# Layer 0 fast path: larger dense super-tiles, evenly divided counting pieces, deferred evacuation of the last window sums, and a different way of clearing the count table

A Trainium2 kernel in raw Bass, reviewed for correctness before it was run.

## The reference

~~~python
import numpy as np
import jax
import jax.numpy as jnp
def _softmax(x, axis=-1):
    return jax.nn.softmax(x, axis=axis)
def _gelu(x):
    return jax.nn.gelu(x, approximate=True)
def _silu(x):
    return jax.nn.silu(x)
def _sigmoid(x):
    return jax.nn.sigmoid(x)
def _layernorm(x, axis=-1, eps=1e-05):
    m = jnp.mean(x, axis=axis, keepdims=True)
    v = jnp.var(x, axis=axis, keepdims=True)
    return (x - m) / jnp.sqrt(v + eps)
def _scatter_add(tgt, idx, src, axis=0):
    return tgt.at[idx].add(src)
def _segment_sum(src, seg, n):
    return jax.ops.segment_sum(src, seg, n)
kernel_name = 'mk_gnn_preln_d2_gnn_r8_a77a34'
def setup_inputs(seed: int=0):
    np.random.seed(seed)
    _w = jnp.asarray
    def _rec_inputs():
        import jax
        import jax.numpy as jnp
        _gk = jax.random.key(seed)
        x = -0.000202 + 1 * jax.random.normal(jax.random.fold_in(_gk, 1), (12500, 64), jnp.float32)
        _s = jax.random.randint(jax.random.fold_in(_gk, 2), (200000,), 0, 12500, jnp.int32)
        _d = jax.random.randint(jax.random.fold_in(_gk, 3), (200000,), 0, 12500, jnp.int32)
        _loop = jnp.arange(12500, dtype=jnp.int32)
        src = jnp.concatenate([_s, _d, _loop])
        dst = jnp.concatenate([_d, _s, _loop])
        _o = jnp.argsort(dst, stable=True)
        src = src[_o]
        dst = dst[_o]
        edge_attr_16 = 0.000254156 + 0.999948 * jax.random.normal(jax.random.fold_in(_gk, 11), (412500, 16), jnp.float32)
        return (x, src, dst, edge_attr_16)
    x, src, dst, edge_attr_16 = _rec_inputs()
    def _L0_gnn_setup():
        import jax, jax.numpy as jnp
        import numpy as np
        N = 12500
        E = 200000
        D_IN = 64
        D_OUT = 64
        key = jax.random.key(seed)
        k1, k2, k3 = jax.random.split(key, 3)
        x = jax.random.normal(k1, (N, D_IN), dtype=jnp.float32)
        edge_index = jax.random.randint(k2, (2, E), 0, N, dtype=jnp.int32)
        W = jax.random.normal(k3, (D_IN, D_OUT), dtype=jnp.float32) * (1.0 / np.sqrt(D_IN))
        b = jnp.zeros((D_OUT,), dtype=jnp.float32)
        return {'x': x, 'edge_index': edge_index, 'W': W, 'b': b}
    _L0_gnn_all = _L0_gnn_setup()
    _L0_gnn_in = {k: v for k, v in _L0_gnn_all.items() if k in ('W', 'b')}
    del _L0_gnn_all
    def _L1_gnn_setup():
        import jax, jax.numpy as jnp
        import numpy as np
        N, E = (6250, 100000)
        NODE_DIM, EDGE_DIM, HEADS = (64, 16, 4)
        C = NODE_DIM // HEADS
        NEG_SLOPE = 0.2
        BN_EPS = 1e-05
        key = jax.random.key(seed)
        ks = jax.random.split(key, 12)
        glorot = lambda k, shape: jax.random.normal(k, shape, jnp.float32) * np.sqrt(2.0 / (shape[0] + shape[-1]))
        return {'x': jax.random.normal(ks[0], (N, NODE_DIM), jnp.float32), 'edge_index': jax.random.randint(ks[1], (2, E), 0, N, jnp.int32), 'edge_attr': jax.random.normal(ks[2], (E, EDGE_DIM), jnp.float32), 'W_l': glorot(ks[3], (NODE_DIM, HEADS * C)), 'b_l': jnp.zeros((HEADS * C,), jnp.float32), 'W_r': glorot(ks[4], (NODE_DIM, HEADS * C)), 'b_r': jnp.zeros((HEADS * C,), jnp.float32), 'W_e': glorot(ks[5], (EDGE_DIM, HEADS * C)), 'att': glorot(ks[6], (HEADS, C)), 'bias': jnp.zeros((HEADS * C,), jnp.float32), 'gamma': jnp.ones((NODE_DIM,), jnp.float32), 'beta': jnp.zeros((NODE_DIM,), jnp.float32)}
    _L1_gnn_all = _L1_gnn_setup()
    _L1_gnn_in = {k: v for k, v in _L1_gnn_all.items() if k in ('W_l', 'b_l', 'W_r', 'b_r', 'W_e', 'att', 'bias', 'gamma', 'beta')}
    del _L1_gnn_all
    return {'x': x, 'src': src, 'dst': dst, 'edge_attr_16': edge_attr_16, 'L0_gnn_W': _L0_gnn_in['W'], 'L0_gnn_b': _L0_gnn_in['b'], 'L1_gnn_W_l': _L1_gnn_in['W_l'], 'L1_gnn_b_l': _L1_gnn_in['b_l'], 'L1_gnn_W_r': _L1_gnn_in['W_r'], 'L1_gnn_b_r': _L1_gnn_in['b_r'], 'L1_gnn_W_e': _L1_gnn_in['W_e'], 'L1_gnn_att': _L1_gnn_in['att'], 'L1_gnn_bias': _L1_gnn_in['bias'], 'L1_gnn_gamma': _L1_gnn_in['gamma'], 'L1_gnn_beta': _L1_gnn_in['beta']}
def reference(x, src, dst, edge_attr_16, L0_gnn_W, L0_gnn_b, L1_gnn_W_l, L1_gnn_b_l, L1_gnn_W_r, L1_gnn_b_r, L1_gnn_W_e, L1_gnn_att, L1_gnn_bias, L1_gnn_gamma, L1_gnn_beta):
    import jax
    import jax.numpy as jnp
    def _L0_gnn_ref(x, edge_index, W, b):
        import jax, jax.numpy as jnp
        import numpy as np
        N = 12500
        E = 200000
        D_IN = 64
        D_OUT = 64
        loop = jnp.arange(N, dtype=edge_index.dtype)
        row = jnp.concatenate([edge_index[0], loop])
        col = jnp.concatenate([edge_index[1], loop])
        ew = jnp.ones(row.shape[0], dtype=x.dtype)
        deg = jax.ops.segment_sum(ew, col, num_segments=N)
        dinv = jnp.where(deg > 0, jax.lax.rsqrt(deg), 0.0)
        norm = dinv[row] * dinv[col]
        h = x @ W
        msg = h[row] * norm[:, None]
        out = jax.ops.segment_sum(msg, col, num_segments=N)
        return out + b
    def _L1_gnn_ref(x, edge_index, edge_attr, W_l, b_l, W_r, b_r, W_e, att, bias, gamma, beta):
        import jax, jax.numpy as jnp
        import numpy as np
        N, E = (6250, 100000)
        NODE_DIM, EDGE_DIM, HEADS = (64, 16, 4)
        C = NODE_DIM // HEADS
        NEG_SLOPE = 0.2
        BN_EPS = 1e-05
        src, dst = (edge_index[0], edge_index[1])
        n = x.shape[0]
        xl = (x @ W_l + b_l).reshape(n, HEADS, C)
        xr = (x @ W_r + b_r).reshape(n, HEADS, C)
        e = (edge_attr @ W_e).reshape(-1, HEADS, C)
        g = jax.nn.leaky_relu(xl[src] + xr[dst] + e, NEG_SLOPE)
        logits = jnp.einsum('ehc,hc->eh', g, att)
        amax = jax.ops.segment_max(logits, dst, num_segments=n)
        ex = jnp.exp(logits - amax[dst])
        denom = jax.ops.segment_sum(ex, dst, num_segments=n)
        alpha = ex / (denom[dst] + 1e-16)
        msg = xl[src] * alpha[..., None]
        out = jax.ops.segment_sum(msg, dst, num_segments=n).reshape(n, HEADS * C) + bias
        mean = out.mean(axis=0)
        var = out.var(axis=0)
        out = (out - mean) * jax.lax.rsqrt(var + BN_EPS) * gamma + beta
        return jax.nn.gelu(out + x, approximate=False)
    edge_index = jnp.stack([src, dst])
    h = jnp.maximum(_layernorm(x, axis=-1), 0.0)
    x = x + _L0_gnn_ref(h, edge_index, L0_gnn_W, L0_gnn_b)
    h = jnp.maximum(_layernorm(x, axis=-1), 0.0)
    x = x + _L1_gnn_ref(h, edge_index, edge_attr_16, L1_gnn_W_l, L1_gnn_b_l, L1_gnn_W_r, L1_gnn_b_r, L1_gnn_W_e, L1_gnn_att, L1_gnn_bias, L1_gnn_gamma, L1_gnn_beta)
    return x
_drawn_inputs = setup_inputs
def setup_inputs(seed=0):
    import zlib
    import numpy as np
    out = dict(_drawn_inputs(seed))
    spreads = {'L0_gnn_b': (0.0, 0.1),
     'L1_gnn_b_l': (0.0, 0.487),
     'L1_gnn_b_r': (0.0, 0.423),
     'L1_gnn_bias': (0.0, 0.8),
     'L1_gnn_gamma': (1.0, 0.2),
     'L1_gnn_beta': (0.0, 0.1)}
    factors = {}
    for name, (base, spread) in spreads.items():
        noise = np.random.default_rng([zlib.crc32(name.encode()), seed]).standard_normal(out[name].shape)
        drawn = base * np.exp(spread * noise) if base else spread * noise
        out[name] = jnp.asarray(drawn.astype(out[name].dtype))
    for name, factor in factors.items():
        out[name] = (out[name] * factor).astype(out[name].dtype)
    return out
~~~

## The kernel before

This version passed the check below.

Parts that the change does not touch are left out, as marked.

~~~python
import concourse.bass as bass
from concourse import mybir
from contextlib import ExitStack
F32 = mybir.dt.float32
BF16 = mybir.dt.bfloat16
I32 = mybir.dt.int32
I16 = mybir.dt.int16
ALU = mybir.AluOpType
ACT = mybir.ActivationFunctionType
AX = mybir.AxisListType
ENG = mybir.EngineType
N = 12500
E = 412500
C = 64
H = 4
HC = C // H
ED = 16
T = 128
GT = 8
SLOTS = 4
GE = GT * T
BODIES = -(-E // (SLOTS * GE))
GROUPS = BODIES * SLOTS
BLK = -(-(GROUPS * GT) // T)
TILES = BLK * T
NP, NJ = 125, 100
JC = 4
CHUNKS = NJ // JC
NW = N + T
CD = C + H
BIG = 1.0e38
SLOPE = 0.2
LN_EPS = 1e-5
BN_EPS = 1e-5
DEN_EPS = 1e-16
PARTS = 5
JP = NJ // PARTS
JE = 10
ENDS = NJ // JE
REAL = -(-E // T)
SLOTS0 = 3
FG = 2 * SLOTS0
K = 29
DW = 6
PIECES = [range(k, min(k + 8, K)) for k in range(0, K, 8)]
HI = -(-N // T)
FAST = -(-REAL // (FG * GT + K))
DENSE0 = FAST * FG * GT
DENSE = FAST * K
assert DENSE0 + DENSE <= TILES
def gnn_kernel(nc, x, src_cols, dst_rows, dst_cols, first_dst, last_dst, edge_rows, w0, b0, w_l, b_l, w_r, b_r, w_e,
               att, bias, gamma, beta, out):
    ctx = ExitStack()
    with ctx:
        def sb(name, shape, dt=F32):
            return ctx.enter_context(nc.sbuf_tensor(name, shape, dt))
        def pb(name, shape, dt=F32):
            return ctx.enter_context(nc.psum_tensor(name, shape, dt))
        def sem(name):
            return ctx.enter_context(nc.semaphore(name))
        def dram(name, shape, dt=F32):
            return nc.dram_tensor(name, shape, dt, kind="Internal").ap()
        loc_rows = dram("loc_rows", [TILES, T], BF16)
        start_rows = dram("start_rows", [TILES, H, T], BF16)
        agg_table = dram("agg_table", [N, C])
        xl_table = dram("xl_table", [N, C])
        xr_table = dram("xr_table", [NW, 3, C], BF16)
        xs = sb("xs", [NP, NJ * C])
        hs_all = sb("hs", [T, NJ * C])
        hs = hs_all[0:NP, :]
        arena = sb("arena", [T, NW])
        acc0 = arena[0:C, :]
        acc1 = arena[0:CD, :]
        loc = sb("loc", [T, TILES], BF16)
        lastm = sb("lastm", [T, TILES], BF16)
        alone = sb("alone", [CD, TILES], BF16)
        open_ = sb("open_", [CD, TILES], BF16)
        cont = open_[0:H, :]
# ... lines 79 to 81 left out
        chain = by_tiles[0:H, :]
        base_row = by_tiles[C:C + 1, :].bitcast(I16)
        sizes = dict(g=SLOTS * GT * C, oh=2 * GE, xrw=SLOTS * GT * 3 * C // 2, oht=GE, msg=2 * GT * CD,
                     lr=GT * C, locr=SLOTS * GE // 2, ea=SLOTS * T, start=SLOTS * (T + 2) // 2)
        RING = SLOTS * GT * C + 2 * GE + HI * 3 * C // 2
# ... lines 87 to 89 left out
        for key, size in sizes.items():
            offs[key] = at
            at += size
        def piece(key):
            return ring[:, offs[key]:offs[key] + sizes[key]]
        gbuf = piece("g").rearrange("p (s t c) -> p s t c", s=SLOTS, t=GT)
        xrw = piece("xrw").bitcast(BF16).rearrange("p (s t k c) -> p s t k c", s=SLOTS, t=GT, k=3)
        oht = piece("oht").bitcast(BF16).rearrange("p (b e) -> p b e", b=2)
        oh = piece("oh").rearrange("p (b t n) -> p b t n", b=2, t=GT)
        msg = piece("msg").rearrange("p (b t c) -> p b t c", b=2, t=GT)
        lr = piece("lr")
        locr = piece("locr").bitcast(BF16).rearrange("p (s e) -> p s e", s=SLOTS)
        eat = piece("ea").rearrange("p (s e) -> p s e", s=SLOTS)
        start = piece("start").bitcast(BF16).rearrange("p (s e) -> p s e", s=SLOTS)
        idx = sb("idx", [T, SLOTS, GT], I32)
        lg = sb("lg", [T, GT * H])
# ... lines 106 to 122 left out
        counts = hs_all[:, 0:T * HI // 2].bitcast(BF16)
        counts_w = hs_all[:, 0:T * HI // 2]
        lo_hot = hs_all[:, T * HI // 2:T * HI // 2 + T].bitcast(BF16).rearrange("p (b l) -> p b l", b=2)
        key_hot = small[:, :].bitcast(BF16).rearrange("p (b k) -> p b k", b=2)
# ... lines 127 to 250 left out
        xsum_set, stage_in, split_a, split_v, acc_zero = (
            sem("xsum_set"), sem("stage_in"), sem("split_a"), sem("split_v"), sem("acc_zero"))
        src_in, low_set, keys_set, hot_set, built, zeroed, zeroed_v, added, kept = (
            sem("src_in"), sem("low_set"), sem("keys_set"), sem("hot_set"), sem("built"), sem("zeroed"), sem("zeroed_v"), sem("added"), sem("kept"))
        dense_made, part_set, half_set, dsum_set, dsum_t, dense_set = (
            sem("dense_made"), sem("part_set"), sem("half_set"), sem("dsum_set"), sem("dsum_t"), sem("dense_set"))
# ... lines 257 to 274 left out
        N_CONST = 14
        N_W = 10 + GT
        COUNTS = -(-(NJ + 1) // GT)
        def wait(eng, s, value):
            if not isinstance(value, int) or value > 0:
                eng.wait_ge(s, value)
        def each_body(eng, body):
# ... lines 282 to 285 left out
        def behind(i, s, lag):
            g = i * SLOTS + s - lag
            if isinstance(i, int) and not 0 <= g < GROUPS:
                return None
            return g, (s - lag) % SLOTS, i + (s - lag) // SLOTS
        def chunks_of(q):
            return range(q * JP // JC, (q + 1) * JP // JC) if 0 <= q < PARTS else ()
        def in_registers(engine, row, start, count, largest):
            return nc.values_load_multi_w_load_instructions(
                row[0:1, bass.ds(start, count)], engines=[engine], min_val=0, max_val=largest,
                skip_runtime_bounds_check_because="dst holds node numbers, and the flag bounds the rest")[1]
        def tile_bases(engine, g):
            return in_registers(engine, base_row, g * GT, GT, N)
        def either(eng, engine, fast, general):
            eng.wait_ge(flags_set, 1)
            allowed = nc.values_load_multi_w_load_instructions(
                flag_i[0:1, 0:1], engines=[engine], min_val=0, max_val=1,
                skip_runtime_bounds_check_because="the flag is 0 or 1")[1][0]
            with eng.If(allowed == 1):
                fast()
# ... lines 306 to 318 left out
        def _(sp):
# ... lines 320 to 364 left out
            for b in range(2):
                sp.wait_ge(lr_out[b], 32 * len(range(b, CHUNKS, 2)))
            def layer1(i):
                for s in range(SLOTS):
                    g = i * SLOTS + s
                    wait(sp, gathered[1][s], i * (16 * GT))
                    if isinstance(i, int) and i == 0:
                        sp.wait_ge(gather_done, 1)
                    sp.dma_start(idx[:, s, :], src_cols[:, bass.ds(g * GT, GT)]).then_inc(idx_in[1][s], 16)
                    bases = tile_bases(ENG.SP, g)
                    wait(sp, g_made, g - SLOTS + 1)
                    wait(sp, segmax_set, g - SLOTS + 1)
# ... lines 377 to 381 left out
                    for t in range(GT):
                        sp.dma_start(xrw[:, s, t], xr_table[bass.ds(bases[t], T)]).then_inc(xrw_in[s], 16)
            each_body(sp, layer1)
            for q in range(PARTS):
# ... lines 386 to 390 left out
        def _(pool):
# ... lines 392 to 407 left out
            for k in range(COUNTS):
                wait(pool, counted, k - 1)
                for t in range(min(GT, NJ + 1 - k * GT)):
                    j = k * GT + t
                    g.indirect_dma_start(out=found[:, k % 2, t, :], out_offset=None, in_=dst_rows,
# ... lines 413 to 425 left out
            pool.wait_ge(counted, COUNTS)
            either(pool, ENG.Pool,
                   lambda: fast_bodies(pool, lambda i: [gather0(i * FG + s, s % SLOTS0, rounds(i, s), SLOTS0) for s in range(FG)]),
                   lambda: each_body(pool, lambda i: [gather0(i * SLOTS + s, s, i + 1, SLOTS) for s in range(SLOTS)]))
            for b in range(2):
                pool.wait_ge(lr_out[b], 32 * len(range(b, CHUNKS, 2)))
            each_body(pool, lambda i: [gather(1, i * SLOTS + s, s, i + 1, xl_table, (lr_out[0], 32 * len(range(0, CHUNKS, 2))),
                                              msg_set) for s in range(SLOTS)])
        @block.vector
        def _(dve):
# ... lines 436 to 474 left out
            dve.wait_ge(rows_ps, 1)
            link(v.tensor_scalar(rowblk[:], ps_g[0:NP, 0, 0:NJ + 1], -1.0, 0.0, ALU.add, ALU.max))
            v.tensor_copy(rowidx[:], rowblk[:]).then_inc(rows_set, 1)
            def count(k):
                n = min(GT, NJ + 1 - k * GT)
                at = slice(k * GT, k * GT + n)
                dve.wait_ge(found_in[k % 2], sum(16 * min(GT, NJ + 1 - r * GT) for r in range(k % 2, k + 1, 2)))
                wait(dve, counted, k)
                link(v.tensor_tensor(less[:, 0:n, :], found[:, k % 2, 0:n, :],
# ... lines 484 to 501 left out
            v.scalar_tensor_tensor(hs3, hs3, 0.0, rstd[:].unsqueeze(2).to_broadcast([NP, NJ, C]),
                                   ALU.max, ALU.mult).then_inc(h_set, 1)
            count(3)
            dve.wait_ge(dstt_in, 16)
# ... lines 506 to 508 left out
            count(4)
            v.tensor_copy(base_row, first_all[C:C + 1, :])
            v.tensor_tensor(blocks(loc_b), blocks(dst_f), base.unsqueeze(2).to_broadcast([T, BLK, T]),
                            ALU.subtract).then_inc(loc_set, 1)
# ... lines 513 to 522 left out
            supers = first_all[:, DENSE0:DENSE0 + DENSE].rearrange("p (b k) -> p b k", k=K)
            v.tensor_reduce(flag[:, 0:1], equal_all[0:1, DENSE0:DENSE0 + DENSE], AX.X, ALU.max)
            v.tensor_reduce(flag[:, 1:2], equal_all[0:1, DENSE0:REAL - 1], AX.X, ALU.min)
            link(v.tensor_tensor(mean[0:1, 0:FAST], supers[0:1, :, K - 1], supers[0:1, :, 0], ALU.subtract))
            link(v.tensor_reduce(flag[:, 2:3], mean[0:1, 0:FAST], AX.X, ALU.max))
            count(7)
            v.tensor_scalar(flag[:, 0:1], flag[:, 0:1], float(DW - 1), None, ALU.is_le)
            v.tensor_scalar(flag[:, 1:2], flag[:, 1:2], 1.0, None, ALU.is_ge)
            link(v.tensor_scalar(flag[:, 2:3], flag[:, 2:3], float(T - DW), None, ALU.is_le))
            link(v.tensor_reduce(flag[:, 3:4], flag[:, 0:3], AX.X, ALU.min))
            v.tensor_copy(flag_i[:], flag[:, 3:4])
            link(v.scalar_tensor_tensor(alone[:, 1:TILES], equal_all[:, 0:TILES - 1], 0.0, open_[:, 1:TILES],
# ... lines 535 to 585 left out
            def keeps(layer, w, b, rows, which):
                return (alone, open_)[which][0:rows, bass.ds(w * GT, GT)] if layer == 0 else keep[:, b, which, :]
            def carry_drop(layer, w, b, rows):
                if layer == 1:
# ... lines 590 to 601 left out
            def carry_firsts(layer, w, b, rows):
                dve.wait_ge(firsts_sb[layer], w + 1)
                v.tensor_copy(windows(b, rows)[:, :, 0], firsts[0:rows, b, :]).then_inc(firsts_set[layer], 1)
            def carry0(w, b):
                def step1():
                    carry_lasts(0, w, b, C)
                    carry_wide(0, w, b, C)
                    carry_drop(0, w, b, C)
                return [step1, lambda: carry_own(0, w, b, C), lambda: carry_scan(0, w, b, C),
                        lambda: carry_firsts(0, w, b, C)]
            def split_table():
                for h in range(2):
                    at = slice(h * HI // 2, (h + 1) * HI // 2)
                    dve.wait_ge(split_a, h + 1)
                    v.tensor_tensor(stage[:, at], stage[:, at], table3[:, at, 0, :], ALU.subtract).then_inc(split_v, 1)
                for h in range(2):
                    at = slice(h * HI // 2, (h + 1) * HI // 2)
                    dve.wait_ge(split_a, h + 3)
                    dve.wait_ge(split_v, h + 1)
                    v.tensor_tensor(table3[:, at, 2, :], stage[:, at], table3[:, at, 1, :], ALU.subtract).then_inc(split_v, 1)
            def keys(i):
                dve.wait_ge(src_in, 16 * (i + 1))
                v.tensor_scalar(lo_i[:], src_d[:], T - 1, None, ALU.bitwise_and).then_inc(low_set, 1)
                v.tensor_scalar(hi_i[:], src_d[:], T.bit_length() - 1, None, ALU.arith_shift_right).then_inc(low_set, 1)
                dve.wait_ge(low_set, 2 * i + 2)
                v.tensor_copy(lo_f[:], lo_i[:])
                v.scalar_tensor_tensor(key_f[:], loc[:, bass.ds(DENSE0 + i * K, K)], float(HI), hi_i[:],
                                       ALU.mult, ALU.add).then_inc(keys_set, 1)
                dve.wait_ge(keys_set, i + 1)
            def hot(i, k):
                wait(dve, built, i * K + k - (1 if k > 0 else 0))
                v.tensor_scalar(lo_hot[:, k % 2, :], iota_b[:], lo_f[:, k:k + 1], None, ALU.is_equal)
                v.tensor_scalar(key_hot[:, k % 2, :], iota_k[:], key_f[:, k:k + 1], None, ALU.is_equal).then_inc(hot_set, 1)
            def add_first(i, k, place):
                to = counts[:, bass.ds(place, HI)]
                if k == 0:
                    dve.wait_ge(zeroed, i + 1)
                    dve.wait_ge(zeroed_v, i + 1)
                dve.wait_ge(built, i * K + k + 1)
                wait(dve, kept, i * K + k)
                wait(dve, added, i * K + k)
                v.tensor_tensor(to, to, built_to[k % 2][:, 0, 0:HI], ALU.add).then_inc(added, 1)
            def dense_rows(i):
                dve.wait_ge(part_set, i + 1)
                v.tensor_tensor(part3, dense_ps[:, 1, :], part3, ALU.add).then_inc(half_set, 1)
                dve.wait_ge(half_set, i + 1)
                wait(dve, dsum_t, i)
                v.tensor_tensor(dsum[:, C:2 * C], dense_ps[:, 0, :], part3, ALU.add).then_inc(dsum_set, 1)
            def dense_add(i):
                first = in_registers(ENG.DVE, base_row, DENSE0 + i * K, 1, N)[0]
                to = acc0b[:, bass.ds(first, T)]
                dve.wait_ge(acc_zero, 1)
                wait(dve, dense_set, i)
                dve.wait_ge(dsum_t, i + 1)
                v.tensor_tensor(to, to, dense_t[C:2 * C, :], ALU.add).then_inc(dense_set, 1)
            def clear():
                v.memset(counts_w[:, T * HI // 4:], 0.0).then_inc(zeroed_v, 1)
            def fast0(i):
                last = isinstance(i, int) and i == FAST - 1
                for s in range(FG):
                    piece = PIECES[s] if s < len(PIECES) else ()
                    if piece:
                        places = in_registers(ENG.DVE, place_row, i * K + piece[0], len(piece), (T - DW) * HI)
                    w = before_group(i, s)
                    steps = carry0(w, (s - 1) % 2) if w is not None else []
                    for r in range(max(6, len(piece))):
                        if r < len(steps):
                            steps[r]()
                        if r in (4, 5) and not (last and s == FG - 1):
                            onehot(0, i * FG + s + 1, (s + 1) % 2, (r - 4) * GT // 2, GT // 2)
                        if r < len(piece):
                            add_first(i, piece[r], places[r])
                            if piece[r] + 2 < K:
                                hot(i, piece[r] + 2)
                    if s == len(PIECES) and not last:
                        keys(i + 1)
                        hot(i + 1, 0)
                        hot(i + 1, 1)
                dense_rows(i)
                if not last:
                    clear()
                dense_add(i)
            def fast_loop():
                split_table()
                keys(0)
                onehot(0, 0, 0)
                dve.wait_ge(split_v, 4)
                clear()
                hot(0, 0)
                hot(0, 1)
                fast_bodies(dve, fast0)
                for step in carry0(FAST * FG - 1, 1):
                    step()
                dve.wait_ge(dense_set, FAST)
                dve.sem_inc(dense_done, 1)
            def layer0(i, s):
                n, w = behind(i, s, 0), behind(i, s, 1)
                if n is not None:
                    onehot(0, n[0], s % 2)
                if w is not None:
                    for step in carry0(w[0], w[1] % 2):
                        step()
            def general_loop():
                each_body(dve, lambda i: [layer0(i, s) for s in range(SLOTS)])
                layer0(BODIES, 0)
                dve.sem_inc(dense_done, 1)
            either(dve, ENG.DVE, fast_loop, general_loop)
            dve.wait_ge(gather_done, 1)
            v.memset(h_turn[C:C + 1], 1.0).then_inc(ones_row, 1)
            def add_sums(q):
                for c in chunks_of(q):
                    dve.wait_ge(acc_t, c + 1)
                    for k in range(JC):
                        j = c * JC + k
                        last = v.scalar_tensor_tensor(xs3[:, j, :], acc_to(c)[:, k * C:(k + 1) * C], dinv[:, j:j + 1],
                                                      xs3[:, j, :], ALU.mult, ALU.add)
                    last.then_inc(x1_set, 1)
            def centre(q):
                at = slice(q * JP, (q + 1) * JP)
                dve.wait_ge(x1_set, (q + 1) * JP // JC)
                link(v.tensor_reduce(mean[:, at], xs3[:, at, :], AX.X, ALU.add))
# ... lines 723 to 730 left out
            def normed(q):
# ... lines 732 to 735 left out
                v.scalar_tensor_tensor(hs3[:, at, :], hs3[:, at, :], 0.0, rstd[:, at].unsqueeze(2).to_broadcast([NP, JP, C]),
                                       ALU.max, ALU.mult).then_inc(h_set, 1)
            def split_xr(c):
                b = c % 2
# ... lines 740 to 766 left out
            def layer1(i, s):
# ... lines 768 to 773 left out
                if y is not None:
# ... lines 775 to 777 left out
                    dve.wait_ge(lt_made, y + 1)
                    v.tensor_tensor_scan(fwd[:], start[0:GT * H, ys, 0:T], lt_ps, -BIG, ALU.add, ALU.max).then_inc(fwd_set, 1)
                if w is not None:
                    w, wb = w[0], w[1] % 2
# ... lines 782 to 807 left out
                if y is not None:
                    dve.wait_ge(carry_set, y + 1)
                    dve.wait_ge(tails_made, y + 1)
                    v.tensor_tensor_scan(runmax[:, 1:GT + 1], chain[:, bass.ds(y * GT, GT)], tails_ps, runmax[:, 0:1],
                                         ALU.min, ALU.max).then_inc(runmax_set, 1)
                if w is not None:
                    carry_firsts(1, w, wb, CD)
                if y is not None:
                    dve.wait_ge(runmax_set, y + 1)
                    v.tensor_tensor(before[:], runmax[:, 0:GT], cont[:, bass.ds(y * GT, GT)], ALU.min).then_inc(before_set, 1)
                    dve.wait_ge(before_set, y + 1)
                    v.tensor_tensor(beforex[:].rearrange("k (t h) -> k t h", h=H), before[:].unsqueeze(2).to_broadcast([H, GT, H]),
# ... lines 820 to 828 left out
                if n is not None:
                    dve.wait_ge(row_set, n + 1)
                    v.scalar_tensor_tensor(lr, lr, SLOPE, lr, ALU.mult, ALU.max).then_inc(leaky_set, 1)
                if y is not None:
                    dve.wait_ge(hist_set, y + 1)
                    v.tensor_tensor_scan(fwd[:], start[0:GT * H, ys, 0:T], lt_ps, hist[:, 0:1], ALU.add, ALU.max).then_inc(fwdh_set, 1)
                if n is not None:
                    dve.wait_ge(leaky_set, n + 1)
                    v.tensor_tensor(lr.rearrange("p (t c) -> p t c", t=GT), lr.rearrange("p (t c) -> p t c", t=GT),
                                    att_s[:].unsqueeze(1).to_broadcast([T, GT, C]), ALU.mult).then_inc(prod_set, 1)
                if y is not None:
                    dve.wait_ge(fwdh_set, y + 1)
                    v.tensor_tensor_scan(segmax[:, ::-1], start[0:GT * H, ys, 1:T + 1][:, ::-1], fwd[:, ::-1], -BIG,
                                         ALU.add, ALU.max).then_inc(segmax_set, 1)
                if ahead is not None:
                    one_hot_t(*ahead)
# ... lines 845 to 906 left out
        def _(act):
# ... lines 908 to 933 left out
            a.activation(dinv[:], dinv[:], ACT.Sqrt, bias=ones[0:NP, 0:1]).then_inc(root_set, 1)
            def keep_sums(layer, w, b, rows, acc, tiles=range(GT), bases=None):
                if bases is None:
                    bases = tile_bases(ENG.Activation, w)
                act.wait_ge(firsts_set[layer], 2 * w + 2)
                for t in tiles:
                    wait(act, acc_set[layer], w * GT + t)
                    act.wait_ge(flags_set, 1)
                    a.activation(acc[:, bass.ds(bases[t], T)], ps_s[0:rows, b, t * T:(t + 1) * T],
                                 ACT.Copy).then_inc(acc_set[layer], 1)
            act.wait_ge(flags_set, 1)
            a.activation(arena[:, :], zero1[:, 0:1].to_broadcast([T, NW]), ACT.Copy).then_inc(acc_zero, 1)
            act.wait_ge(acc_zero, 1)
            def split_table():
                act.wait_ge(stage_in, 32)
                act.wait_ge(loc_out, 16)
                act.wait_ge(start_out, 16 * H)
                for k in range(2):
                    for h in range(2):
                        at = slice(h * HI // 2, (h + 1) * HI // 2)
                        wait(act, split_v, h + 1 if k == 1 else 0)
                        a.activation(table3[:, at, k, :], stage[:, at], ACT.Copy).then_inc(split_a, 1)
            def clear():
                a.activation(counts_w[:, 0:T * HI // 4], zero1[:, 0:1].to_broadcast([T, T * HI // 4]), ACT.Copy).then_inc(zeroed, 1)
            def keep_counts(i, k, place):
                if k == 0:
                    act.wait_ge(zeroed, i + 1)
                    act.wait_ge(zeroed_v, i + 1)
                wait(act, kept, i * K + k)
                act.wait_ge(built, i * K + k + 1)
                act.wait_ge(flags_set, 1)
                a.activation(counts[:, bass.ds(place + HI, (DW - 1) * HI)], built_to[k % 2][:, 1, 0:(DW - 1) * HI],
                             ACT.Copy).then_inc(kept, 1)
            def dense_part(i):
                act.wait_ge(dense_made, i + 1)
                wait(act, dsum_t, i)
                a.activation(part3, dense_ps[:, 2, :], ACT.Copy).then_inc(part_set, 1)
            def fast0(i):
                last = isinstance(i, int) and i == FAST - 1
                for s in range(FG):
                    w = before_group(i, s)
                    piece = PIECES[s] if s < len(PIECES) else ()
                    if piece:
                        places = in_registers(ENG.Activation, place_row, i * K + piece[0], len(piece), (T - DW) * HI)
                    if w is not None:
                        bases = tile_bases(ENG.Activation, w)
                    for r in range(max(GT // 2 + 3, len(piece))):
                        if r < len(piece):
                            keep_counts(i, piece[r], places[r])
                        if w is not None and 3 <= r < GT // 2 + 3:
                            keep_sums(0, w, (s - 1) % 2, C, acc0, range(2 * r - 6, 2 * r - 4), bases)
                dense_part(i)
                if not last:
                    clear()
            def fast_loop():
                split_table()
                act.wait_ge(split_v, 4)
                clear()
                fast_bodies(act, fast0)
                keep_sums(0, FAST * FG - 1, 1, C, acc0)
                act.wait_ge(acc_set[0], FAST * FG * GT)
                act.sem_inc(gather_done, 1)
            def layer0(i, s):
                w = behind(i, s, 1)
                if w is not None:
                    keep_sums(0, w[0], w[1] % 2, C, acc0)
            def general_loop():
                each_body(act, lambda i: [layer0(i, s) for s in range(SLOTS)])
                layer0(BODIES, 0)
                act.wait_ge(acc_set[0], GROUPS * GT)
                act.sem_inc(gather_done, 1)
            either(act, ENG.Activation, fast_loop, general_loop)
            def square(q):
                act.wait_ge(cent1_set, q + 1)
                wait(act, var_set, q)
                a.activation(squares1[:, q % 2].rearrange("p j c -> p (j c)"), hs[:, q * JP * C:(q + 1) * JP * C],
                             ACT.Square).then_inc(sq1_set, 1)
            def root(q):
                at = slice(q * JP, (q + 1) * JP)
                act.wait_ge(var_set, q + 2)
                a.activation(rstd[:, at], rstd[:, at], ACT.Sqrt, bias=eps_ln[:, 0:1]).then_inc(std_set, 1)
            def turned(c):
                act.wait_ge(h1_t, c + 1)
                wait(act, lr_ps, c - 1)
# ... lines 1018 to 1038 left out
            def layer1(i, s):
                y, w = behind(i, s, 1), behind(i, s, 3)
                if w is not None:
                    keep_sums(1, w[0], w[1] % 2, CD, acc1)
                if y is not None:
                    y = y[0]
# ... lines 1045 to 1061 left out
        def _(pe):
# ... lines 1063 to 1065 left out
            for k in range(BLK):
                m.matmul(ps_g[0:NP, 0, 0:NJ + 1], in_b[:, k, :], jlt[:, k, :], start=(k == 0), stop=False)
                last = m.matmul(ps_g[0:NP, 0, 0:NJ + 1], ge_b[:, k, 0:NP], ones_b[:, 0:NJ + 1], start=False, stop=(k == BLK - 1))
            last.then_inc(rows_ps, 1)
            def turn_rows(c, to):
# ... lines 1071 to 1075 left out
            for c in range(CHUNKS + 1):
# ... lines 1077 to 1079 left out
                if c > 0:
# ... lines 1081 to 1083 left out
                    for k in range(JC):
                        last = m.matmul(ps_g[0:NP, d % 2, k * C:(k + 1) * C], h_turn[0:C, d % 2, k, :], w0_s[:], start=True, stop=True)
                    last.then_inc(lin_ps, 1)
            def sums(layer, g, b, rows, rows_of, tiles=range(GT)):
# ... lines 1088 to 1090 left out
                for t in tiles:
                    last = m.matmul(ps_s[0:rows, b, t * T:(t + 1) * T], rows_of(t), oh[:, b, t, :], start=True, stop=True)
                if tiles[-1] == GT - 1:
                    last.then_inc(summed[layer], 1)
            def layer0(i, s):
                pe.wait_ge(gathered[0][s], 16 * GT * (i + 1))
                sums(0, i * SLOTS + s, s % 2, C, lambda t: gbuf[:, s, t, :])
            def build(i, k):
                pe.wait_ge(hot_set, i * K + k + 1)
                for s in (added, kept):
                    wait(pe, s, i * K + k - (1 if k > 0 else 0))
                if k == 1:
                    wait(pe, dense_set, i)
                m.matmul(built_to[k % 2][:, 0, 0:HI], lo_hot[:, k % 2, :], key_hot[:, k % 2, 0:HI], start=True, stop=True)
                m.matmul(built_to[k % 2][:, 1, 0:(DW - 1) * HI], lo_hot[:, k % 2, :], key_hot[:, k % 2, HI:DW * HI],
                         start=True, stop=True).then_inc(built, 1)
            def dense(i, between):
                by_hi = counts.rearrange("p (d h) -> p h d", h=HI)
                pe.wait_ge(added, i * K + K)
                pe.wait_ge(kept, i * K + K)
                for h in range(HI):
                    if h == HI // 4:
                        between()
                    last = m.matmul(dense_ps.rearrange("p k c -> p (k c)"), by_hi[:, h, :], table3[:, h].rearrange("p k c -> p (k c)"),
                                    start=(h == 0), stop=(h == HI - 1))
                last.then_inc(dense_made, 1)
            def dense_turn(i):
                pe.wait_ge(consts_f, 1)
                pe.wait_ge(dsum_set, i + 1)
                m.transpose(dense_t, dsum[:], ident[:]).then_inc(dsum_t, 1)
            def gathered_sums(i, s, tiles):
                if tiles[0] == 0:
                    pe.wait_ge(gathered[0][s % SLOTS0], 16 * GT * rounds(i, s))
                sums(0, i * FG + s, s % 2, C, lambda t: gbuf[:, s % SLOTS0, t, :], tiles)
            def fast0(i):
                for s, piece in enumerate(PIECES):
                    for r in range(max(GT // 2, len(piece))):
                        if r < len(piece):
                            build(i, piece[r])
                        if r < GT // 2:
                            gathered_sums(i, s, range(2 * r, 2 * r + 2))
                dense(i, lambda: gathered_sums(i, len(PIECES), range(GT)))
                dense_turn(i)
                for s in range(len(PIECES) + 1, FG):
                    gathered_sums(i, s, range(GT))
            either(pe, ENG.PE, lambda: fast_bodies(pe, fast0), lambda: each_body(pe, lambda i: [layer0(i, s) for s in range(SLOTS)]))
            pe.wait_ge(gather_done, 1)
            pe.wait_ge(dense_done, 1)
            def product(d):
                pe.wait_ge(h1t_set, d + 1)
                wait(pe, xl_kept, d - 1)
                wait(pe, xr_kept, d - 1)
                for k in range(JC):
                    last = m.matmul(ps_g[0:NP, d % 2, k * 2 * C:(k + 1) * 2 * C], h_turn[:, d % 2, k, :], wlr[:], start=True, stop=True)
                last.then_inc(lr_ps, 1)
            pe.wait_ge(ones_row, 1)
            for q in range(PARTS + 2):
                for c in chunks_of(q):
                    wait(pe, x1_set, c - 1)
                    for k in range(JC):
                        last = m.matmul(acc_to(c)[:, k * C:(k + 1) * C], acc0_n[:, c * JC + k, :], ident2[:], start=True, stop=True)
                    last.then_inc(acc_t, 1)
                for c in chunks_of(q - 2):
                    pe.wait_ge(h_set, q)
                    wait(pe, h1t_set, c - 1)
                    turn_rows(c, h1_t)
                    if c > 0:
                        product(c - 1)
            product(CHUNKS - 1)
            pe.wait_ge(xl_kept, CHUNKS)
            pe.wait_ge(xr_kept, CHUNKS)
            def layer1(i, s):
                n, y, z = (behind(i, s, lag) for lag in (0, 1, 2))
                if y is not None:
# ... lines 1165 to 1169 left out
                if z is not None:
# ... lines 1171 to 1176 left out
                    pe.wait_ge(resc_set, z + 1)
                    m.matmul(resc_ps, by_chan[:], resc[:], start=True, stop=True).then_inc(ext_made, 1)
                if n is not None:
                    n = n[0]
                    pe.wait_ge(consts_f, 1)
                    pe.wait_ge(edge_in[s], 48 * (i + 1))
                    wait(pe, row_set, n)
                    m.matmul(rows_to, eat[:, s, :], web[:], start=True, stop=False)
                if y is not None:
                    pe.wait_ge(consts_f, 1)
                    pe.wait_ge(tails_set, y + 1)
                    m.matmul(tails_ps, by_head[:], tails[:], start=True, stop=True).then_inc(tails_made, 1)
                if n is not None:
                    pe.wait_ge(consts_f, 1)
                    pe.wait_ge(oht_set, n + 1)
                    pe.wait_ge(xrw_in[s], 16 * GT * (i + 1))
                    for t in range(GT):
                        for k in range(3):
                            last = m.matmul(rows_to[:, t * C:(t + 1) * C], oht[:, s % 2, t * T:(t + 1) * T], xrw[:, s, t, k, :],
                                            start=False, stop=(t == GT - 1 and k == 2))
                    last.then_inc(g_made, 1)
                if y is not None:
                    pe.wait_ge(consts_f, 1)
                    pe.wait_ge(beforex_set, y + 1)
                    m.matmul(hist_ps, beforex[:], ones[0:H, 0:1], start=True, stop=True).then_inc(hist_made, 1)
                if z is not None:
                    pe.wait_ge(msg_set, z + 1)
# ... lines 1204 to 1224 left out
_INS = ["x", "src_cols", "dst_rows", "dst_cols", "first_dst", "last_dst", "edge_rows", "L0_gnn_W", "L0_gnn_b", "L1_gnn_W_l",
# ... lines 1226 to 1240 left out
def kernel(**inputs):
# ... lines 1242 to 1244 left out
    laid = lay_out(inputs)
    nc = _bacc.Bacc("TRN2", target_bir_lowering=False, num_devices=1)
    arrays, args = {}, []
    for name in _INS:
        a = laid[name]
        arrays[f"in_{name}_dram"] = a
        args.append(nc.dram_tensor(f"in_{name}_dram", a.shape, _mybir.dt.from_np(a.dtype), kind="ExternalInput").ap())
    args.append(nc.dram_tensor("out_dram", (N, C), F32, kind="ExternalOutput").ap())
# ... lines 1253 to 1256 left out
~~~

## The change

The change moves more layer 0 edge tiles from the gathered path to the dense count-matrix path by raising K to 35, which cuts the fast bodies from 42 to 39. It divides the counting work into four nearly equal pieces. ScalarE holds back the last three window sums of a group until the next step, and TensorE starts its gathered sums three rounds later, so count builds are not stalled behind evacuation. VectorE's repeated clear becomes a bf16 in-place multiply by zero, which can use a faster mode than a memset.

~~~diff
--- before.py
+++ after.py
@@ -39,11 +39,13 @@
 ENDS = NJ // JE
 REAL = -(-E // T)
 SLOTS0 = 3
 FG = 2 * SLOTS0
-K = 29
+K = 35
 DW = 6
-PIECES = [range(k, min(k + 8, K)) for k in range(0, K, 8)]
+COUNTED = 4
+PIECES = [range(K * s // COUNTED, K * (s + 1) // COUNTED) for s in range(COUNTED)]
+LATE = 3
 HI = -(-N // T)
 FAST = -(-REAL // (FG * GT + K))
 DENSE0 = FAST * FG * GT
 DENSE = FAST * K
@@ -631,8 +633,9 @@
             def hot(i, k):
                 wait(dve, built, i * K + k - (1 if k > 0 else 0))
                 v.tensor_scalar(lo_hot[:, k % 2, :], iota_b[:], lo_f[:, k:k + 1], None, ALU.is_equal)
                 v.tensor_scalar(key_hot[:, k % 2, :], iota_k[:], key_f[:, k:k + 1], None, ALU.is_equal).then_inc(hot_set, 1)
+            half = counts_w[:, T * HI // 4:].bitcast(BF16)
             def add_first(i, k, place):
                 to = counts[:, bass.ds(place, HI)]
                 if k == 0:
                     dve.wait_ge(zeroed, i + 1)
@@ -653,10 +656,13 @@
                 dve.wait_ge(acc_zero, 1)
                 wait(dve, dense_set, i)
                 dve.wait_ge(dsum_t, i + 1)
                 v.tensor_tensor(to, to, dense_t[C:2 * C, :], ALU.add).then_inc(dense_set, 1)
-            def clear():
-                v.memset(counts_w[:, T * HI // 4:], 0.0).then_inc(zeroed_v, 1)
+            def clear(first=False):
+                if first:
+                    v.memset(half, 0.0).then_inc(zeroed_v, 1)
+                else:
+                    v.tensor_scalar(half, half, 0.0, None, ALU.mult).then_inc(zeroed_v, 1)
             def fast0(i):
                 last = isinstance(i, int) and i == FAST - 1
                 for s in range(FG):
                     piece = PIECES[s] if s < len(PIECES) else ()
@@ -685,9 +691,9 @@
                 split_table()
                 keys(0)
                 onehot(0, 0, 0)
                 dve.wait_ge(split_v, 4)
-                clear()
+                clear(first=True)
                 hot(0, 0)
                 hot(0, 1)
                 fast_bodies(dve, fast0)
                 for step in carry0(FAST * FG - 1, 1):
@@ -974,15 +980,21 @@
                     w = before_group(i, s)
                     piece = PIECES[s] if s < len(PIECES) else ()
                     if piece:
                         places = in_registers(ENG.Activation, place_row, i * K + piece[0], len(piece), (T - DW) * HI)
+                    early = s == 0 or s == len(PIECES) + 1
+                    late = 0 if early or (isinstance(w, int) and w == 0) else LATE
+                    turn = [] if w is None else [(w - 1, s % 2, t) for t in range(GT - late, GT)] + [
+                        (w, (s - 1) % 2, t) for t in range(GT if s >= len(PIECES) else GT - LATE)]
                     if w is not None:
-                        bases = tile_bases(ENG.Activation, w)
-                    for r in range(max(GT // 2 + 3, len(piece))):
+                        bases = in_registers(ENG.Activation, base_row, w * GT - late, len(turn), N)
+                    for r in range(max(len(piece), late, len(turn) - late + 3)):
                         if r < len(piece):
                             keep_counts(i, piece[r], places[r])
-                        if w is not None and 3 <= r < GT // 2 + 3:
-                            keep_sums(0, w, (s - 1) % 2, C, acc0, range(2 * r - 6, 2 * r - 4), bases)
+                        at = r if r < late else r - 3 + late
+                        if (r < late or r >= 3) and at < len(turn):
+                            g, b, t = turn[at]
+                            keep_sums(0, g, b, C, acc0, [t], {t: bases[at]})
                 dense_part(i)
                 if not last:
                     clear()
             def fast_loop():
@@ -1123,13 +1135,13 @@
                     pe.wait_ge(gathered[0][s % SLOTS0], 16 * GT * rounds(i, s))
                 sums(0, i * FG + s, s % 2, C, lambda t: gbuf[:, s % SLOTS0, t, :], tiles)
             def fast0(i):
                 for s, piece in enumerate(PIECES):
-                    for r in range(max(GT // 2, len(piece))):
+                    for r in range(max(LATE + GT // 2, len(piece))):
                         if r < len(piece):
                             build(i, piece[r])
-                        if r < GT // 2:
-                            gathered_sums(i, s, range(2 * r, 2 * r + 2))
+                        if 0 <= r - LATE < GT // 2:
+                            gathered_sums(i, s, range(2 * (r - LATE), 2 * (r - LATE) + 2))
                 dense(i, lambda: gathered_sums(i, len(PIECES), range(GT)))
                 dense_turn(i)
                 for s in range(len(PIECES) + 1, FG):
                     gathered_sums(i, s, range(GT))
~~~

## The check

The check is the build for the chip, then a run in the instruction-level simulator with its race detector on. The run must end, and the outputs must be finite and agree with the reference within bounds. The ways it can end:

A. it passes
B. a data race: two accesses to the same memory (SBUF, PSUM or DRAM) that nothing orders, a PSUM bank conflict among them
C. a semaphore race: a wait that different increments can meet, or an increment or clear that is not ordered with a wait and can change what the wait sees
D. deadlock or hang: instructions wait on each other for ever, whether the build finds the cycle, the simulator stops, or the run times out
E. NaN or inf turns up in an output or on the way
F. wrong values: finite, but they differ from the reference by more than the check allows
G. a read of memory that was never written or still holds another tile's data, or an access out of bounds
H. the build refuses the kernel: no space, an operand or instruction that the hardware rules do not allow, or a check of the builder such as low-precision accumulation
I. the chip stops the program with an error

## The review, before the run

**Sizes.** REAL = 3223, so FAST = ceil(3223/83) = 39, DENSE0 = 1872 and DENSE = 1365. The sum 3237 is within TILES = 3328. PIECES become [0,8), [8,17), [17,26), [26,35): still four, so FG = 6 leaves steps 4 and 5. `mean[0:1, 0:FAST]` fits in NJ = 100 columns.

**Which branch runs.** The flag requires `supers[0:1, :, K - 1] - supers[0:1, :, 0]` to be at most `T - DW` = 122. There are 412500 edges over 12500 nodes, 33 per node. With K = 29 the span is about 28·128/33 = 109 nodes, which passes. With K = 35 it is about 34·128/33 = 132, and the spread is only a few nodes. So `flag[:, 2:3]` should be 0 and every engine takes the general branch. That costs speed, but it guards correctness: a 35-tile super would not fit the 128-node count table. The changed fast code is then built but not run.

**General branch.**
- It shares `keep_sums`, `sums`, `carry0`, `onehot` and the gathers with the fast path.
- ACT evacuates 404 groups. `layer0(BODIES, 0)` handles group 403, and the wait `GROUPS * GT` = 3232 matches the increments.
- `dense_done` gets one increment from either branch.
- `acc0b` stays zero from the ACT arena fill, so the `ident2` product adds nothing wrong.
- The doubt is whether hidden lines rely on fast-only waits, such as `loc_out` and `start_out` in `split_table`, for ring reuse. The previous version probably never ran this branch on this data.

**ACT order, if the fast path ran.**
- In body 0, step 1 keeps tiles 0–4 of group 0, with late = 0 because w == 0.
- Steps 2 and 3 each keep three old tiles and five new ones. Step 4 keeps 3 + 8 and step 5 keeps 8.
- The next step 0 keeps five tiles of group 5, and step 1 takes its last three.
- The tail `keep_sums(0, FAST * FG - 1, 1, ...)` keeps all eight. The total is 234·8 = 1872, in the exact sequence that `wait(act, acc_set[layer], w * GT + t)` needs.
- The late buffer `s % 2` is the parity of w − 1, so the PSUM half is right.
- `w * GT - late` is never negative: it is 5 at w = 1.

**PE against ACT.** PE's group g reuses the half that ACT empties of g − 2. ACT's late tiles come at rounds 0–2, after `keep_counts` for builds 0–2. PE issues builds 0–3 before its first pair at r = 3. Build 3 needs only the first two of that piece kept, so no cycle forms. The range `max(LATE + GT // 2, len(piece))` is 8 or 9, so all four pairs run. `dense` calls group 4 with its late tiles at ACT step 4, which has no counts to wait for. `dense_turn` needs DVE to reach group 4 only.

**Clear.** `half` is 6272 bf16 values over the same bytes as the old memset. The first clear is still a memset, so `half * 0.0` never reads the stage's bit patterns, and later contents are finite counts. PE's read of the counts precedes it through `dense_made`, `part_set` and `dense_rows`. The Trainium skill's VectorE page supports the motive: a memset takes one cycle per element, while SBUF bf16 `tensor_scalar` can reach the 4× mode.

**Build.** ACT holds up to 9 places and 8 bases at once, 17 registers against 16 before; step 4 loads 11 bases and no places. The K-wide key buffers grow by 24 bytes per partition each. Neither looks decisive, though the SBUF slack is not visible. Odd int16 starts were already used with K = 29. `bass.ds(place + HI, (DW - 1) * HI)` ends at 12544 = T·HI at most.

**Least trusted.** The general branch, now selected by the span test, with its ring reuse in lines not shown.

Chances: A 0.73, B 0.08, C 0.02, D 0.05, E 0.01, F 0.04, G 0.02, H 0.05, I 0.00.

Forecast: A

## The result

The version failed with a semaphore race.

~~~text
SemaphoreRace: The program ends on core 0 but no engine of the core is ordered after these semaphore increments. Wait for each on core 0 before the program ends (a plain Pool drain also waits for Pool's own DMAs):
  semaphore $168 stage_in: SP (I-80) (incremented it to 32)
~~~

## The repair

A later version passed the same check. Against the failing version:

~~~diff
--- before.py
+++ after.py
@@ -34,19 +34,19 @@
 BN_EPS = 1e-5
 DEN_EPS = 1e-16
 PARTS = 5
 JP = NJ // PARTS
 JE = 10
 ENDS = NJ // JE
 REAL = -(-E // T)
 SLOTS0 = 3
 FG = 2 * SLOTS0
-K = 35
+K = 29
 DW = 6
 COUNTED = 4
 PIECES = [range(K * s // COUNTED, K * (s + 1) // COUNTED) for s in range(COUNTED)]
 LATE = 3
 HI = -(-N // T)
 FAST = -(-REAL // (FG * GT + K))
 DENSE0 = FAST * FG * GT
 DENSE = FAST * K
 assert DENSE0 + DENSE <= TILES
@@ -975,23 +975,24 @@
                 wait(act, dsum_t, i)
                 a.activation(part3, dense_ps[:, 2, :], ACT.Copy).then_inc(part_set, 1)
             def fast0(i):
                 last = isinstance(i, int) and i == FAST - 1
                 for s in range(FG):
                     w = before_group(i, s)
                     piece = PIECES[s] if s < len(PIECES) else ()
                     if piece:
                         places = in_registers(ENG.Activation, place_row, i * K + piece[0], len(piece), (T - DW) * HI)
-                    early = s == 0 or s == len(PIECES) + 1
-                    late = 0 if early or (isinstance(w, int) and w == 0) else LATE
-                    turn = [] if w is None else [(w - 1, s % 2, t) for t in range(GT - late, GT)] + [
-                        (w, (s - 1) % 2, t) for t in range(GT if s >= len(PIECES) else GT - LATE)]
+                    none_left = s == 0 or s > COUNTED or (isinstance(w, int) and w == 0)
+                    late = 0 if none_left else LATE
+                    turn = []
                     if w is not None:
+                        turn += [(w - 1, s % 2, t) for t in range(GT - late, GT)]
+                        turn += [(w, (s - 1) % 2, t) for t in range(GT if s >= COUNTED else GT - LATE)]
                         bases = in_registers(ENG.Activation, base_row, w * GT - late, len(turn), N)
                     for r in range(max(len(piece), late, len(turn) - late + 3)):
                         if r < len(piece):
                             keep_counts(i, piece[r], places[r])
                         at = r if r < late else r - 3 + late
                         if (r < late or r >= 3) and at < len(turn):
                             g, b, t = turn[at]
                             keep_sums(0, g, b, C, acc0, [t], {t: bases[at]})
                 dense_part(i)
@@ -1007,18 +1008,19 @@
                 act.sem_inc(gather_done, 1)
             def layer0(i, s):
                 w = behind(i, s, 1)
                 if w is not None:
                     keep_sums(0, w[0], w[1] % 2, C, acc0)
             def general_loop():
                 each_body(act, lambda i: [layer0(i, s) for s in range(SLOTS)])
                 layer0(BODIES, 0)
                 act.wait_ge(acc_set[0], GROUPS * GT)
+                act.wait_ge(stage_in, 32)
                 act.sem_inc(gather_done, 1)
             either(act, ENG.Activation, fast_loop, general_loop)
             def square(q):
                 act.wait_ge(cent1_set, q + 1)
                 wait(act, var_set, q)
                 a.activation(squares1[:, q % 2].rearrange("p j c -> p (j c)"), hs[:, q * JP * C:(q + 1) * JP * C],
                              ACT.Square).then_inc(sq1_set, 1)
             def root(q):
                 at = slice(q * JP, (q + 1) * JP)
~~~

## Which parts matter

Each of these was run through the same check:

- only the part of the repair at lines 43 to 43 (from `K = 35`) of the failing version: passed the check
- only the part of the repair at lines 984 to 989 (from `early = s == 0 or s == len(PIECES) + 1`) of the failing version: failed with a semaphore race, as before
- only the part of the repair at lines 1016 to 1016 (from `act.sem_inc(gather_done, 1)`) of the failing version: passed the check

## Why

The fault is the new constant `K = 35` combined with a wait that only one of two runtime branches performs.

**The branch.** The flag that `either` tests includes a span test. It takes `supers[0:1, :, K - 1] - supers[0:1, :, 0]` per super-tile, keeps the largest, and requires `T - DW` = 122 or less. There are 412500 edges, self-loops included, over 12500 nodes, which is 33 per node. A tile of 128 edges therefore covers about 3.88 nodes.

- With `K = 29` the first and last tiles are 28 apart, about 109 nodes. The test holds.
- With `K = 35` they are 34 apart, about 132 nodes. The spread of such a span is only about two nodes, so the largest one is well above 122. The flag becomes 0 and the engines take the general branch.

**The wait.** SP raises `stage_in` to 32, as the message says. The printed wait for it is `act.wait_ge(stage_in, 32)` in ScalarE's `split_table`, which only `fast_loop` calls. VectorE's `split_table` waits for `split_a`, so it is ordered after the load only through ScalarE, and it too belongs to the fast branch.

`general_loop` on ScalarE waits for `acc_set[0]` and then raises `gather_done`, without a wait for `stage_in`. In the failing run SP still raised the semaphore to 32, no engine was ordered after that, and the program ended. That is exactly the message: "no engine of the core is ordered after these semaphore increments".

The message names only `stage_in`. `split_table` also waits for `loc_out` and `start_out`, but the check did not report those two.

**The repair.** The runs of its parts decide.

- `act.wait_ge(stage_in, 32)` in `general_loop`, alone, passed with `K` still 35. This cures the reported fault, because the general branch now orders ScalarE after the load before `gather_done`. Since a line in `general_loop` changed the outcome, the run also confirms that ScalarE took this branch at `K = 35`, and that the branch otherwise gives right values.
- `K = 29` alone passed. The span test holds again and the fast branch supplies the wait. For the missing wait this only avoids the path: `general_loop` is still wrong, and other input that fails the flag should meet the same message (not run). It is nevertheless what makes the dense path run, because at 35 the larger dense share falls back to the general path.
- The rewrite from `early = s == 0 or s == len(PIECES) + 1` to `none_left` and the split building of `turn`, alone, failed as before. It has nothing to do with the fault.

Passing with only `K = 29` also shows that the late evacuation, the even pieces and the multiply-by-zero clear pass when the fast branch runs. At `K = 35` none of that code was reached.

**Not settled.** The flag's value was never printed, and two other terms enter its minimum, so the span test as the failing term rests on arithmetic. How SP issues the load stands in lines left out.

## On a chip

Nothing shown proves harm on a chip: the printed general path does not read `stage`, and the run with only the added wait gave right values. The Trainium skill's page "DMA: Bandwidth & Descriptors" says only the full completion count shows that a transfer has landed, so an unwaited load could in principle land after its bytes were reused or after the program ended. Whether the bytes of `stage` are reused is not shown.

## The review in hindsight

The review found the decisive fact: "So `flag[:, 2:3]` should be 0 and every engine takes the general branch." It named that branch as the least trusted place and noted that the earlier version had probably never run it on this data.

Its next sentence, "That costs speed, but it guards correctness", is right about the count table, which is the reason it gives. What the review did not ask is whether the two branches leave the same semaphore state behind. The doubt it then raised, "whether hidden lines rely on fast-only waits, such as `loc_out` and `start_out` in `split_table`, for ring reuse", named two of the three waits at the head of that function and left out the first, `act.wait_ge(stage_in, 32)`. It also asked only about ring reuse, not about an increment that nobody waits for.

The printed code showed that this wait sits inside a function called only from `fast_loop`, and that ScalarE's `general_loop` has no counterpart. Checking each semaphore waited for in `split_table` against the general path would have raised C well above 0.02. SP's increment stands in lines left out, so certainty was not available.

## What to carry to other kernels

When a constant feeds a runtime test that chooses between two paths, work out with the actual input which path the new value selects. Then list every semaphore waited for in one path only, and check that the other path, or the code after both, also orders an engine behind any of its increments by a DMA that still happen. A load whose data the chosen path never reads still needs some engine ordered after its completion before the program ends, or this check refuses it. A pass on the usual path says nothing about the fallback.
